# A change to a kernel

A Trainium2 kernel in raw Bass. Each change is traced through the code before it is run; then its result is given, and at the end why.

## The inputs

From the reference program:

~~~python
kernel_name = 'mk_rec_standalone_d1_rec_r8_16dac0'
~~~

The reference program's inputs, by name, type and shape:

~~~text
r_keys: float32 [512, 1024, 64]
r_queries: float32 [512, 64]
L0_rec_W_att: float32 [64, 64]
L0_rec_gru_Wx: float32 [64, 192]
L0_rec_gru_Wh: float32 [64, 192]
L0_rec_gru_b_in: float32 [192]
L0_rec_gru_b_rec: float32 [192]
L0_rec_agru_Wx: float32 [64, 128]
L0_rec_agru_Wh: float32 [64, 128]
L0_rec_agru_b: float32 [128]
~~~

## The kernel

This version passes the check below. Parts that the changes do not touch are left out, as marked.

~~~python
from contextlib import ExitStack
import concourse.bass as bass
from concourse import mybir
F32 = mybir.dt.float32
BF16 = mybir.dt.bfloat16
ALU = mybir.AluOpType
ACT = mybir.ActivationFunctionType
AX_X = mybir.AxisListType.X
P = 128
CHUNK = 4
BODY = 2 * CHUNK
def recurrent_attention_kernel(nc, keys_t, queries_t, weight_columns, bias_columns, agru_b_row, out):
    n_chunks, _, chunk_cols = keys_t.shape
    U = weight_columns.shape[0]
    COLS = chunk_cols // CHUNK
    T = n_chunks * CHUNK
    GC = COLS // 2
    GROUPS = (0, 1)
    HALVES = P // U
    TM = T // P
    BM = HALVES * COLS // P
    assert HALVES == 2 and GC == P and T % BODY == 0
    BODIES = T // BODY
    ROW0 = BODY
    PAIRS, ONES = 32 // BODY, 16 // BODY
    outs_dram = nc.dram_tensor("gru_outputs", (BODIES, 2, P, CHUNK, COLS), F32).ap()
    logits_dram = nc.dram_tensor("logits", (T + ROW0, HALVES, COLS), F32).ap()
    attn_dram = nc.dram_tensor("attention", (HALVES, T, COLS), F32).ap()
# ... lines 29 to 31 left out
    with ExitStack() as ctx:
        def sb(name, shape, dtype=F32):
            return ctx.enter_context(nc.sbuf_tensor(name, shape, dtype))
        def bank(name):
            return ctx.enter_context(nc.psum_tensor(name, [P, 512], F32))
        def sem(name):
            return ctx.enter_context(nc.semaphore(name))
        def sems(name):
            return [sem(f"{name}_{'ab'[g]}") for g in GROUPS]
        weights = sb("weights", [P, 11, U])
        GX_Z, GX_R, GX_H, GH_Z, GH_R, GH_H, AX_R, AX_C, AH_R, AH_C, ATT = range(11)
        BIASES = 6
        B_R, B_Z, B_RH, B_XH, B_AR, B_AC = range(BIASES)
# ... lines 45 to 56 left out
        r_gate = sb("r_gate", [P, 2, GC])
        z_gate = sb("z_gate", [P, 2, GC])
        z_rest = sb("z_rest", [P, 2, GC])
        gated = sb("gated", [P, 2, GC])
        kept = sb("kept", [P, 2, GC])
# ... lines 62 to 67 left out
        attn_rest = sb("attn_rest", [P, 2, COLS])
        a_new = sb("a_new", [P, 2, COLS])
        a_kept = sb("a_kept", [P, 2, COLS])
        state = sb("state", [P, 2, COLS])
        r_bank = [bank(f"r_bank_{'ab'[g]}") for g in GROUPS]
        z_bank = [bank(f"z_bank_{'ab'[g]}") for g in GROUPS]
        c_bank = [bank(f"c_bank_{'ab'[g]}") for g in GROUPS]
# ... lines 75 to 80 left out
        x_loaded = [sem("x_loaded_0"), sem("x_loaded_1")]
        x_used = sem("x_used")
        h_ready, r_summed, rh_summed, z_summed = sems("h_ready"), sems("r_summed"), sems("rh_summed"), sems("z_summed")
        x_summed = sems("x_summed")
        r_ready, z_ready, zr_ready = sems("r_ready"), sems("z_ready"), sems("z_rest_ready")
        gated_ready, cand_ready, new_ready = sems("gated_ready"), sems("cand_ready"), sems("new_ready")
        kept_ready, prod_ready = sems("kept_ready"), sems("prod_ready")
        outs_stored = [sem("outs_stored_0"), sem("outs_stored_1")]
        logits_summed, logits_copied, logits_stored = sem("logits_summed"), sem("logits_copied"), sem("logits_stored")
# ... lines 90 to 92 left out
        back, back_copied, back_copied_late = sem("back"), sem("back_copied"), sem("back_copied_late")
        attn_stored = [sem("attn_stored_first"), sem("attn_stored_rest")]
        a_loaded = [sem("a_loaded_0"), sem("a_loaded_1")]
        ax_summed, ar_summed, rc_summed = sems("ax_summed"), sems("ar_summed"), sems("rc_summed")
        ar_ready, rest_ready = sems("ar_ready"), sem("rest_ready")
        agated_ready, acand_ready, anew_ready = sems("agated_ready"), sems("acand_ready"), sems("anew_ready")
        s_ready, akept_ready = sems("s_ready"), sems("akept_ready")
        out_stored, table_loaded = sem("out_stored"), sem("table_loaded")
        def gcols(g):
            return slice(g * GC, (g + 1) * GC)
        def lanes(half):
            return slice(half * U, (half + 1) * U)
        def h_at(s):
            s = s % BODY
            return h[:, s // CHUNK, s % CHUNK, :]
        def x_at(s):
            s = s % BODY
            return x[:, s // CHUNK, s % CHUNK, :]
        def attn_at(s):
            return attn[:, s // CHUNK, s % CHUNK, :]
        N_WEIGHT_DMAS = HALVES + 1
        N_TURN = TM * BM
        PER_COPY = 4
        N_COPY = N_TURN // PER_COPY
        assert TM == 2 * PER_COPY and BM == 4
        def turn_bank(n):
            return (r_bank + z_bank)[n % 4]
        block = ctx.enter_context(nc.Block())
        @block.sync
        def _(sp):
            def load_x(dram, k, b):
                for half in range(HALVES):
                    rows = lanes(half)
                    src = (dram[k, b, rows] if isinstance(k, int)
                           else dram[bass.ds(k, 1), b, rows].rearrange("a p s c -> (a p) s c"))
                    sp.dma_start(x[lanes(1 - half), b], src).then_inc(x_loaded[b], 16)
            def store_outs(k, b):
                for g in GROUPS:
                    sp.wait_ge(h_ready[g], k * BODY + (CHUNK * (b + 1) + 1))
                dst = (outs_dram[k, b] if isinstance(k, int)
                       else outs_dram[bass.ds(k, 1), b].rearrange("a p s c -> (a p) s c"))
                sp.dma_start(dst, h[:, b]).then_inc(outs_stored[b], 16)
            def store_logits(k):
                sp.wait_ge(logits_copied, k * BODY + BODY)
                for half in range(HALVES):
                    dst = (logit_bodies[k, half] if isinstance(k, int)
                           else logit_bodies[bass.ds(k, 1), half].rearrange("a i c -> (a i) c"))
                    sp.dma_start(dst, logit_rows[half * U:half * U + BODY, :]).then_inc(logits_stored, 16)
            def load_attn(k, b):
                for half in range(HALVES):
                    src = (attn_bodies[k, b, half].rearrange("(a s) c -> a s c", a=1) if isinstance(k, int)
                           else attn_bodies[bass.ds(k, 1), b, half])
                    sp.dma_start(attn[lanes(half), b],
                                 src.broadcast_to((U, CHUNK, COLS))).then_inc(a_loaded[b], 16)
# ... lines 147 to 162 left out
            with sp.Fori(0, BODIES - 1) as k:
# ... lines 164 to 167 left out
                store_logits(k)
            sp.wait_ge(x_loaded[0], 32 * BODIES)
            sp.sem_inc(x_loaded[0], 32)
            def load_rows(m0, m1, part):
                for half in range(HALVES):
                    sp.dma_start(time_rows[:, m0:m1, half * COLS:(half + 1) * COLS],
                                 logits_dram[ROW0 + m0 * P:ROW0 + m1 * P, half].rearrange("(m p) c -> p m c", p=P)
                                 ).then_inc(rows_loaded[part], 16)
            EARLY = (ROW0 + (TM - 1) * P) // BODY
            sp.wait_ge(logits_stored, 32 * (EARLY + 1))
# ... lines 178 to 181 left out
            store_logits(BODIES)
            sp.wait_ge(logits_stored, 32 * (BODIES + 2))
            load_rows(TM - 1, TM, 1)
            for b in range(2):
                sp.wait_ge(outs_stored[b], 16 * (BODIES + 1))
            sp.wait_ge(x_used, T)
            sp.wait_ge(x_summed[0], T + 1)
            for b in range(2):
                load_x(outs_dram, 0, b)
            for half in range(HALVES):
                sp.wait_ge(back_copied, (half + 1) * BM // HALVES)
                sp.wait_ge(back_copied_late, (half + 1) * BM // HALVES)
                for m0, m1, part in ((0, 1, 0), (1, TM, 1)):
                    sp.dma_start(attn_dram[half, m0 * P:m1 * P].rearrange("(m p) c -> p m c", p=P),
                                 time_rows[:, m0:m1, half * COLS:(half + 1) * COLS]).then_inc(attn_stored[part], 16)
            sp.wait_ge(attn_stored[0], 16 * HALVES)
            for b in range(2):
                load_attn(0, b)
            sp.wait_ge(attn_stored[1], 16 * HALVES)
            with sp.Fori(0, BODIES - 1) as k:
                for b in range(2):
                    sp.wait_ge(x_used, k * BODY + (T + CHUNK * (b + 1)))
                    load_x(outs_dram, k + 1, b)
                    for g in GROUPS:
                        sp.wait_ge(anew_ready[g], k * BODY + (CHUNK * (b + 1) + 1))
                    sp.wait_ge(rest_ready, k * BODY + (CHUNK * (b + 1) + 1))
                    load_attn(k + 1, b)
            sp.wait_ge(x_loaded[0], 32 * (2 * BODIES + 1))
            sp.sem_inc(x_loaded[0], 32)
            for g in GROUPS:
                sp.wait_ge(s_ready[g], T + 1)
            sp.dma_start(out, state[:, (T - 1) % 2, :]).then_inc(out_stored, 16)
            sp.wait_ge(out_stored, 16)
        @block.gpsimd
        def _(pool):
            nc.gpsimd.memset(ident[:], 0.0).then_inc(id_zeroed, 1)
            pool.wait_ge(id_zeroed, 1)
            nc.gpsimd.affine_select(out=ident[:], in_=ident[:], compare_op=ALU.not_equal, fill=1.0, base=0,
                                    pattern=[[-1, P]], channel_multiplier=1).then_inc(id_ready, 1)
            for g in GROUPS:
                pool.sem_inc(kept_ready[g], 1)
                pool.sem_inc(prod_ready[g], 1)
                nc.gpsimd.memset(a_kept[:, 1, gcols(g)], 0.0).then_inc(akept_ready[g], 1)
            pool.wait_ge(qw_ready, 1)
            def product(s, g):
                nc.gpsimd.tensor_tensor(prod[:, (s - 1) % BODY, gcols(g)], h_at(s - 1)[:, gcols(g)], qw[:, gcols(g)],
                                        ALU.mult).then_inc(prod_ready[g], 1)
            with pool.Fori(0, T, BODY) as t0:
                for s in range(BODY):
                    due = t0 + (s + 2)
                    if s % 4 == 0:
                        summed = t0 + (s + 5)
                    for g in GROUPS:
                        pool.wait_ge(z_ready[g], due)
                        nc.gpsimd.tensor_tensor(kept[:, g], z_gate[:, g], h_at(s - 1)[:, gcols(g)],
                                                ALU.mult).then_inc(kept_ready[g], 1)
                        if g == 0 and s % 4 == 0:
                            pool.wait_ge(logits_summed, summed)
                        product(s, g)
            for g in GROUPS:
                pool.wait_ge(h_ready[g], T + 1)
                product(BODY, g)
            with pool.Fori(0, T, BODY) as t0:
                soon = t0 + 1
                for s in range(BODY):
                    due, soon = soon, t0 + (s + 2)
                    for g in GROUPS:
                        pool.wait_ge(anew_ready[g], due)
                        nc.gpsimd.tensor_tensor(state[:, (s - 1) % 2, gcols(g)], a_new[:, (s - 1) % 2, gcols(g)],
                                                a_kept[:, (s - 1) % 2, gcols(g)], ALU.add).then_inc(s_ready[g], 1)
                        pool.wait_ge(s_ready[g], due)
                        if g == 0:
                            pool.wait_ge(rest_ready, soon)
                        nc.gpsimd.tensor_tensor(a_kept[:, s % 2, gcols(g)], attn_rest[:, s % 2, gcols(g)],
                                                state[:, (s - 1) % 2, gcols(g)], ALU.mult).then_inc(akept_ready[g], 1)
            for g in GROUPS:
                pool.wait_ge(anew_ready[g], T + 1)
                pool.wait_ge(akept_ready[g], T + 1)
                nc.gpsimd.tensor_tensor(state[:, (T - 1) % 2, gcols(g)], a_new[:, (T - 1) % 2, gcols(g)],
                                        a_kept[:, (T - 1) % 2, gcols(g)], ALU.add).then_inc(s_ready[g], 1)
        @block.scalar
        def _(act):
            for g in GROUPS:
                for q in (r_ready[g], z_ready[g], zr_ready[g], ar_ready[g]):
                    act.sem_inc(q, 1)
            act.sem_inc(rest_ready, 1)
            act.wait_ge(consts_ready, 3)
            nc.scalar.activation(r_gate[:, 0, 0:1], prod[:, BODY - 2, 0:1], ACT.Sigmoid).then_inc(table_loaded, 1)
            act.wait_ge(table_loaded, 1)
            def copy_logits(t0):
                act.wait_ge(logits_summed, t0 + (BODY + 2))
                act.wait_ge(logits_stored, t0 * PAIRS + 32)
                nc.scalar.activation(logit_rows[:], logit_bank[:, 0:COLS], ACT.Copy).then_inc(logits_copied, BODY)
            with act.Fori(0, T, BODY) as t0:
                for s in range(BODY):
                    if s == 2:
                        copy_logits(t0)
                    due = t0 + (s + 2)
                    for g in GROUPS:
                        act.wait_ge(r_summed[g], due)
                        nc.scalar.activation(r_gate[:, g], r_bank[g][:, 0:GC], ACT.Sigmoid).then_inc(r_ready[g], 1)
                        act.wait_ge(z_summed[g], due)
                        nc.scalar.activation(z_gate[:, g], z_bank[g][:, 0:GC], ACT.Sigmoid).then_inc(z_ready[g], 1)
                        nc.scalar.activation(z_rest[:, g], z_bank[g][:, 0:GC], ACT.Sigmoid,
                                             scale=-1.0).then_inc(zr_ready[g], 1)
            copy_logits(T)
            for m in range(BM):
                act.wait_ge(stat_ready, m + 1)
                nc.scalar.activation(batch_rows[:, m], batch_rows[:, m], ACT.Exp, bias=softmax_stat[:, 1, m:m + 1],
                                     accum_out=softmax_stat[:, 2, m:m + 1]).then_inc(exp_ready, 1)
            nc.scalar.activation(r_gate[:, 0, 0:1], prod[:, BODY - 2, 0:1], ACT.Sigmoid).then_inc(table_loaded, 1)
            act.wait_ge(table_loaded, 2)
            for m in range(BM):
                act.wait_ge(back, 2 * m + 2)
                nc.scalar.activation(time_rows[:, PER_COPY:, m * P:(m + 1) * P],
                                     turn_bank(2 * m + 1)[:].rearrange("p (k c) -> p k c", k=PER_COPY),
                                     ACT.Copy).then_inc(back_copied_late, 1)
            with act.Fori(0, T, BODY) as t0:
                pairs = t0 * PAIRS + 32
                for s in range(BODY):
                    due = t0 + (s + 2)
                    if s % CHUNK == 0:
                        act.wait_ge(a_loaded[s // CHUNK], pairs)
                    nc.scalar.activation(attn_rest[:, s % 2], attn_at(s), ACT.Copy, bias=1.0,
                                         scale=-1.0).then_inc(rest_ready, 1)
                    for g in GROUPS:
                        act.wait_ge(ar_summed[g], due)
                        nc.scalar.activation(r_gate[:, g], r_bank[g][:, 0:GC], ACT.Sigmoid).then_inc(ar_ready[g], 1)
        @block.vector
        def _(dve):
            nc.vector.memset(bias_w[:], 0.0).then_inc(split_done, 1)
            nc.vector.memset(ones[:], 1.0).then_inc(consts_ready, 1)
# ... lines 314 to 320 left out
            nc.vector.tensor_copy(bias_sum[:, B_RH], bias_raw[:, 5])
            nc.vector.tensor_copy(bias_sum[:, B_XH], bias_raw[:, 2]).then_inc(split_done, 1)
            dve.wait_ge(split_done, 2)
            nc.vector.tensor_copy(bias_part[:, 0], bias_sum[:]).then_inc(split_done, 1)
# ... lines 325 to 332 left out
            dve.wait_ge(qw_summed, 1)
            nc.vector.tensor_copy(qw[:], logit_bank[:, 0:COLS]).then_inc(qw_ready, 1)
            for g in GROUPS:
                for q in (gated_ready[g], cand_ready[g], new_ready[g], agated_ready[g], acand_ready[g]):
                    dve.sem_inc(q, 1)
                nc.vector.memset(h_at(-1)[:, gcols(g)], 0.0).then_inc(h_ready[g], 1)
                nc.vector.memset(a_new[:, 1, gcols(g)], 0.0).then_inc(anew_ready[g], 1)
            def vec_parts(g):
                return vec_bank[:, g * GC:(g + 1) * GC], vec_bank[:, (2 + g) * GC:(3 + g) * GC]
            def gru_gated(due, s, g):
                dve.wait_ge(r_ready[g], due)
                dve.wait_ge(rh_summed[g], due)
                nc.vector.tensor_tensor(gated[:, g], c_bank[g][:, 0:GC], r_gate[:, g], ALU.mult).then_inc(gated_ready[g], 1)
            def gru_cand(due, s, g):
                cand, new = vec_parts(g)
                dve.wait_ge(gated_ready[g], due)
                nc.vector.tensor_tensor(cand, c_bank[g][:, GC:2 * GC], gated[:, g], ALU.add).then_inc(cand_ready[g], 1)
            def gru_new(due, s, g):
                cand, new = vec_parts(g)
                dve.wait_ge(cand_ready[g], due)
                dve.wait_ge(zr_ready[g], due)
                nc.vector.scalar_tensor_tensor(new, cand, 0.0, z_rest[:, g], ALU.max, ALU.mult).then_inc(new_ready[g], 1)
            def gru_h(due, stored, s, g):
                cand, new = vec_parts(g)
                dve.wait_ge(new_ready[g], due)
                dve.wait_ge(kept_ready[g], due)
                if g == 0 and s % CHUNK == 0:
                    dve.wait_ge(outs_stored[s // CHUNK], stored)
                nc.vector.tensor_tensor(h_at(s)[:, gcols(g)], new, kept[:, g], ALU.add).then_inc(h_ready[g], 1)
            with dve.Fori(0, T, BODY) as t0:
                stored = t0 * ONES + 16
                for s in range(BODY):
                    due = t0 + (s + 2)
                    for g in GROUPS:
                        gru_gated(due, s, g)
                    for g in GROUPS:
                        gru_cand(due, s, g)
                    for g in GROUPS:
                        gru_new(due, s, g)
                    for g in GROUPS:
                        gru_h(due, stored, s, g)
            for n in range(N_COPY):
                part, m = n // BM, n % BM
# ... lines 376 to 378 left out
                if part == 1:
# ... lines 380 to 382 left out
                    nc.vector.tensor_scalar(softmax_stat[:, 1, m:m + 1], softmax_stat[:, 0, m:m + 1], -1.0, None,
                                            ALU.mult).then_inc(stat_ready, 1)
            for m in range(BM):
                dve.wait_ge(exp_ready, m + 1)
                nc.vector.reciprocal(softmax_stat[:, 3, m:m + 1], softmax_stat[:, 2, m:m + 1]).then_inc(stat_ready, 1)
                dve.wait_ge(stat_ready, BM + m + 1)
                nc.vector.tensor_scalar(batch_rows[:, m], batch_rows[:, m], softmax_stat[:, 3, m:m + 1], None,
                                        ALU.mult).then_inc(probs_ready, 1)
            for m in range(BM):
                dve.wait_ge(back, 2 * m + 1)
# ... lines 393 to 395 left out
            def agru_gated(due, s, g):
                dve.wait_ge(ar_ready[g], due)
                dve.wait_ge(rc_summed[g], due)
                nc.vector.tensor_tensor(gated[:, g], c_bank[g][:, 0:GC], r_gate[:, g],
                                        ALU.mult).then_inc(agated_ready[g], 1)
            def agru_cand(due, s, g):
                cand, _ = vec_parts(g)
                dve.wait_ge(agated_ready[g], due)
                nc.vector.tensor_tensor(cand, z_bank[g][:, 0:GC], gated[:, g], ALU.add).then_inc(acand_ready[g], 1)
            def agru_new(due, pairs, s, g):
                cand, _ = vec_parts(g)
                dve.wait_ge(acand_ready[g], due)
                if g == 0 and s % CHUNK == 0:
                    dve.wait_ge(a_loaded[s // CHUNK], pairs)
                nc.vector.scalar_tensor_tensor(a_new[:, s % 2, gcols(g)], cand, 0.0, attn_at(s)[:, gcols(g)],
                                               ALU.max, ALU.mult).then_inc(anew_ready[g], 1)
            with dve.Fori(0, T, BODY) as t0:
                pairs = t0 * PAIRS + 32
                for s in range(BODY):
                    due = t0 + (s + 2)
                    for g in GROUPS:
                        agru_gated(due, s, g)
                    for g in GROUPS:
                        agru_cand(due, s, g)
                    for g in GROUPS:
                        agru_new(due, pairs, s, g)
        @block.tensor
        def _(pe):
            def own(dst, w, moving, start, stop):
                for half in range(HALVES):
                    last = nc.tensor.matmul(dst[lanes(half)], weights[lanes(half), w], moving[lanes(half)],
                                            start=start, stop=stop, skip_group_check=True)
                return last
            def from_x(dst, w, moving):
                for half in range(HALVES):
                    last = nc.tensor.matmul(dst[lanes(half)], weights[lanes(1 - half), w], moving[lanes(1 - half)],
                                            start=True, stop=False, skip_group_check=True)
                return last
            def add_bias(dst, part, stop=False):
                for half in range(HALVES):
                    last = nc.tensor.matmul(dst[lanes(half)], bias_w[lanes(1 - half), part], ones[lanes(1 - half)],
                                            start=False, stop=stop, skip_group_check=True)
                return last
            def alone():
                pe.wait_ge(consts_ready, 3)
            counts = [pe.alloc_register(f"pe_count_{i}") for i in range(4)]
            def count(i, base, more):
                pe.reg_add(counts[i], base, more)
                return counts[i]
            pe.wait_ge(w_loaded, 16 * N_WEIGHT_DMAS)
            own(logit_bank[:, 0:COLS], ATT, q_t[:], True, True).then_inc(qw_summed, 1)
            for g in GROUPS:
                for q in (r_summed[g], rh_summed[g], z_summed[g], ar_summed[g], rc_summed[g]):
                    pe.sem_inc(q, 1)
            pe.wait_ge(qw_ready, 1)
            pe.sem_inc(logits_summed, BODY)
            pe.wait_ge(consts_ready, 3)
            pe.wait_ge(bias_loaded, 16 * 3 * HALVES)
            def gru_x_r(g, s):
                from_x(r_bank[g][:, 0:GC], GX_R, x_at(s)[:, gcols(g)])
                add_bias(r_bank[g][:, 0:GC], B_R)
            def gru_x_z(g, s):
                from_x(z_bank[g][:, 0:GC], GX_Z, x_at(s)[:, gcols(g)])
                add_bias(z_bank[g][:, 0:GC], B_Z)
            def gru_x_h(g, s):
                last = from_x(c_bank[g][:, GC:2 * GC], GX_H, x_at(s)[:, gcols(g)])
                add_bias(c_bank[g][:, GC:2 * GC], B_XH)
                add_bias(c_bank[g][:, 0:GC], B_RH).then_inc(x_summed[g], 1)
                return last
            def logit(i, g, last):
                for half in range(HALVES):
                    mm = nc.tensor.matmul(logit_bank[lanes(half), gcols(g)],
                                          row_sum[lanes(half), BODY - 1 - i:BODY - 1 - i + U],
                                          prod[lanes(half), i, gcols(g)],
                                          start=(i == 0 and g == 0), stop=last, skip_group_check=True)
                return mm
            pe.wait_ge(x_loaded[0], 32)
            gru_x_r(0, 0)
            gru_x_z(0, 0)
            gru_x_h(0, 0)
            with pe.Fori(0, T, BODY) as t0:
                soon, full = count(0, t0, 1), count(2, t0, BODY)
                for s in range(BODY):
                    due, soon = soon, count((s + 1) % 2, t0, s + 2)
                    for g in GROUPS:
                        hs = h_at(s - 1)[:, gcols(g)]
                        o, n, due_o = 1 - g, s + g, (due, soon)[g]
                        alone()
                        pe.wait_ge(h_ready[g], due)
                        pe.wait_ge(x_summed[g], due)
                        own(r_bank[g][:, 0:GC], GH_R, hs, False, True).then_inc(r_summed[g], 1)
                        next_chunk = g == 1 and n % CHUNK == 0
                        if next_chunk:
                            loads = count(3, t0 * PAIRS, (n // BODY + 1) * 32)
                        alone()
                        if next_chunk:
                            pe.wait_ge(x_loaded[n // CHUNK % 2], loads)
                        pe.wait_ge(r_ready[o], due_o)
                        gru_x_r(o, n)
                        own(c_bank[g][:, 0:GC], GH_H, hs, False, True).then_inc(rh_summed[g], 1)
                        alone()
                        pe.wait_ge(zr_ready[o], due_o)
                        gru_x_z(o, n)
                        own(z_bank[g][:, 0:GC], GH_Z, hs, False, True).then_inc(z_summed[g], 1)
                        alone()
                        pe.wait_ge(cand_ready[o], due_o)
                        last = gru_x_h(o, n)
                        if g == 0 and s % CHUNK == CHUNK - 1:
                            last.then_inc(x_used, CHUNK)
                        alone()
                        pe.wait_ge(prod_ready[g], due)
# ... lines 507 to 515 left out
                    mm = logit(i, g, i == BODY - 1)
                mm.then_inc(logits_summed, 1)
            pe.wait_ge(id_ready, 1)
            pe.wait_ge(x_summed[0], T + 1)
            for g in GROUPS:
                pe.wait_ge(zr_ready[g], T + 1)
            for n in range(N_COPY):
                part, m = n // BM, n % BM
                if m == 0:
                    pe.wait_ge(rows_loaded[part], 16 * HALVES)
                if n >= 4:
                    pe.wait_ge(turned_copied, n - 3)
                for k in range(PER_COPY):
                    last = nc.tensor.transpose(turn_bank(n)[:, k * P:(k + 1) * P],
                                               time_rows[:, part * PER_COPY + k, m * P:(m + 1) * P], ident[:])
                last.then_inc(turned, 1)
            for n in range(N_COPY):
                m, part = n // 2, n % 2
                pe.wait_ge(probs_ready, m + 1)
                if n >= 4:
                    pe.wait_ge((back_copied, back_copied_late)[part], m - 1)
                for k in range(PER_COPY):
                    last = nc.tensor.transpose(turn_bank(n)[:, k * P:(k + 1) * P],
                                               batch_rows[:, m, (part * PER_COPY + k) * P:(part * PER_COPY + k + 1) * P],
                                               ident[:])
                last.then_inc(back, 1)
            pe.wait_ge(back_copied, BM)
            pe.wait_ge(back_copied_late, BM)
            def agru_x_r(g, s):
                from_x(r_bank[g][:, 0:GC], AX_R, x_at(s)[:, gcols(g)])
                add_bias(r_bank[g][:, 0:GC], B_AR).then_inc(ax_summed[g], 1)
            def agru_x_c(g, s):
                last = from_x(z_bank[g][:, 0:GC], AX_C, x_at(s)[:, gcols(g)])
                add_bias(z_bank[g][:, 0:GC], B_AC, True).then_inc(ax_summed[g], 1)
                return last
            def from_kept(g, s):
                return a_kept[:, (s - 1) % 2, gcols(g)]
            pe.wait_ge(x_loaded[0], 32 * (BODIES + 2))
            agru_x_r(0, 0)
            agru_x_c(0, 0)
            pe.wait_ge(akept_ready[0], 1)
            own(c_bank[0][:, 0:GC], AH_C, from_kept(0, 0), True, False)
            pe.wait_ge(ax_summed[0], 2)
            own(r_bank[0][:, 0:GC], AH_R, from_kept(0, 0), False, False)
            with pe.Fori(0, T, BODY) as t0:
                soon = count(0, t0, 1)
                for s in range(BODY):
                    due, soon = soon, count((s + 1) % 2, t0, s + 2)
                    for g in GROUPS:
                        ns = a_new[:, (s - 1) % 2, gcols(g)]
                        o, n, due_o = 1 - g, s + g, (due, soon)[g]
                        twice = count(2, t0 * 2, 2 * (n + 1))
                        alone()
                        pe.wait_ge(anew_ready[g], due)
                        own(r_bank[g][:, 0:GC], AH_R, ns, False, True).then_inc(ar_summed[g], 1)
                        next_chunk = g == 1 and n % CHUNK == 0
                        if next_chunk:
                            loads = count(3, t0 * PAIRS, 32 * (BODIES + 1 + 2 * (n // BODY)))
                        alone()
                        if next_chunk:
                            pe.wait_ge(x_loaded[n // CHUNK % 2], loads)
                        pe.wait_ge(ar_ready[o], due_o)
                        agru_x_r(o, n)
                        own(c_bank[g][:, 0:GC], AH_C, ns, False, True).then_inc(rc_summed[g], 1)
                        alone()
                        pe.wait_ge(acand_ready[o], due_o)
                        last = agru_x_c(o, n)
                        if g == 0 and s % CHUNK == CHUNK - 1:
                            last.then_inc(x_used, CHUNK)
                        alone()
                        pe.wait_ge(akept_ready[o], due_o)
                        own(c_bank[o][:, 0:GC], AH_C, from_kept(o, n), True, False)
                        alone()
                        pe.wait_ge(ax_summed[o], twice)
                        own(r_bank[o][:, 0:GC], AH_R, from_kept(o, n), False, False)
def kernel(r_keys, r_queries, L0_rec_W_att, L0_rec_gru_Wx, L0_rec_gru_Wh, L0_rec_gru_b_in, L0_rec_gru_b_rec,
           L0_rec_agru_Wx, L0_rec_agru_Wh, L0_rec_agru_b):
    import numpy as np
    import concourse.bacc as bacc
    from concourse.bass_utils import run_bass_kernel_spmd
    B, T, E = r_keys.shape
    half = B // 2
    keys = np.asarray(r_keys).reshape(2, half, T // CHUNK, CHUNK, E)
    arrays = {
        "keys_t": keys.transpose(2, 0, 4, 3, 1).reshape(T // CHUNK, 2 * E, CHUNK * half),
        "queries_t": np.asarray(r_queries).reshape(2, half, -1).transpose(0, 2, 1).reshape(-1, half),
        "weight_columns": np.concatenate([np.asarray(w) for w in (
            L0_rec_gru_Wx, L0_rec_gru_Wh, L0_rec_agru_Wx, L0_rec_agru_Wh, np.asarray(L0_rec_W_att).T)], axis=1),
        "bias_columns": np.concatenate([np.asarray(b).reshape(-1, E) for b in (
            L0_rec_gru_b_in, L0_rec_gru_b_rec, L0_rec_agru_b)]).T,
        "agru_b_row": np.tile(np.asarray(L0_rec_agru_b).reshape(1, 2, 1, E), (1, 1, 2, 1)).reshape(1, 2, 2 * E),
    }
    arrays = {k: np.ascontiguousarray(v) for k, v in arrays.items()}
    nc = bacc.Bacc("TRN2", target_bir_lowering=False, num_devices=1)
    args = [nc.dram_tensor(f"in_{k}", v.shape, F32, kind="ExternalInput").ap() for k, v in arrays.items()]
    out = nc.dram_tensor("out_state", (2 * E, half), F32, kind="ExternalOutput").ap()
    recurrent_attention_kernel(nc, *args, out)
    r = run_bass_kernel_spmd(nc, [{f"in_{k}": v for k, v in arrays.items()}], core_ids=[0])
    state = r.results[0]["out_state"]
    return np.ascontiguousarray(state.reshape(2, E, half).transpose(0, 2, 1).reshape(B, E))
~~~

## The check

Each version is built for the chip and then run in the instruction-level simulator with its race detector on. The run must end, and the outputs must be finite and agree with the reference within bounds. A version can fail by a data race, a semaphore race, a deadlock, NaN or inf, wrong values, a read of memory that it has not written, or a refusal by the build. The simulator fills memory that was never written with NaN and refuses most reads of bytes that still belong to an earlier tile.

## Change 1, to the kernel above

~~~diff
--- before.py
+++ after.py
@@ -38,6 +38,9 @@
             return ctx.enter_context(nc.semaphore(name))
         def sems(name):
             return [sem(f"{name}_{'ab'[g]}") for g in GROUPS]
+        PARTS = ((0, slice(0, GC // 2)), (1, slice(GC // 2, GC)))
+        def part_sems(name):
+            return [[sem(f"{name}_{'ab'[g]}{part}") for part, _ in PARTS] for g in GROUPS]
         weights = sb("weights", [P, 11, U])
         GX_Z, GX_R, GX_H, GH_Z, GH_R, GH_H, AX_R, AX_C, AH_R, AH_C, ATT = range(11)
         BIASES = 6
@@ -81,9 +84,9 @@
         x_loaded = [sem("x_loaded_0"), sem("x_loaded_1")]
         x_used = sem("x_used")
         h_ready, r_summed, rh_summed, z_summed = sems("h_ready"), sems("r_summed"), sems("rh_summed"), sems("z_summed")
-        x_summed = sems("x_summed")
+        xr_summed, xz_summed, xh_summed = sems("xr_summed"), sems("xz_summed"), sems("xh_summed")
         r_ready, z_ready, zr_ready = sems("r_ready"), sems("z_ready"), sems("z_rest_ready")
-        gated_ready, cand_ready, new_ready = sems("gated_ready"), sems("cand_ready"), sems("new_ready")
+        gated_ready, cand_ready, new_ready = part_sems("gated_ready"), part_sems("cand_ready"), part_sems("new_ready")
         kept_ready, prod_ready = sems("kept_ready"), sems("prod_ready")
         outs_stored = [sem("outs_stored_0"), sem("outs_stored_1")]
         logits_summed, logits_copied, logits_stored = sem("logits_summed"), sem("logits_copied"), sem("logits_stored")
@@ -93,13 +96,18 @@
         back, back_copied, back_copied_late = sem("back"), sem("back_copied"), sem("back_copied_late")
         attn_stored = [sem("attn_stored_first"), sem("attn_stored_rest")]
         a_loaded = [sem("a_loaded_0"), sem("a_loaded_1")]
-        ax_summed, ar_summed, rc_summed = sems("ax_summed"), sems("ar_summed"), sems("rc_summed")
+        axr_summed, axc_summed, ar_summed, rc_summed = (
+            sems(name) for name in ("axr_summed", "axc_summed", "ar_summed", "rc_summed"))
         ar_ready, rest_ready = sems("ar_ready"), sem("rest_ready")
-        agated_ready, acand_ready, anew_ready = sems("agated_ready"), sems("acand_ready"), sems("anew_ready")
+        agated_ready, acand_ready, anew_ready = part_sems("agated_ready"), part_sems("acand_ready"), sems("anew_ready")
         s_ready, akept_ready = sems("s_ready"), sems("akept_ready")
         out_stored, table_loaded = sem("out_stored"), sem("table_loaded")
         def gcols(g):
             return slice(g * GC, (g + 1) * GC)
+        def hid_part(g):
+            return c_bank[g][:, 0:GC]
+        def inp_part(g):
+            return c_bank[g][:, GC:2 * GC]
         def lanes(half):
             return slice(half * U, (half + 1) * U)
         def h_at(s):
@@ -185,7 +193,7 @@
             for b in range(2):
                 sp.wait_ge(outs_stored[b], 16 * (BODIES + 1))
             sp.wait_ge(x_used, T)
-            sp.wait_ge(x_summed[0], T + 1)
+            sp.wait_ge(xh_summed[0], T + 2)
             for b in range(2):
                 load_x(outs_dram, 0, b)
             for half in range(HALVES):
@@ -206,8 +214,9 @@
                         sp.wait_ge(anew_ready[g], k * BODY + (CHUNK * (b + 1) + 1))
                     sp.wait_ge(rest_ready, k * BODY + (CHUNK * (b + 1) + 1))
                     load_attn(k + 1, b)
-            sp.wait_ge(x_loaded[0], 32 * (2 * BODIES + 1))
-            sp.sem_inc(x_loaded[0], 32)
+            for loaded, count in ((x_loaded[0], 2 * BODIES + 1), (a_loaded[0], BODIES)):
+                sp.wait_ge(loaded, 32 * count)
+                sp.sem_inc(loaded, 32)
             for g in GROUPS:
                 sp.wait_ge(s_ready[g], T + 1)
             sp.dma_start(out, state[:, (T - 1) % 2, :]).then_inc(out_stored, 16)
@@ -296,17 +305,22 @@
                 nc.scalar.activation(time_rows[:, PER_COPY:, m * P:(m + 1) * P],
                                      turn_bank(2 * m + 1)[:].rearrange("p (k c) -> p k c", k=PER_COPY),
                                      ACT.Copy).then_inc(back_copied_late, 1)
+            def rest(s):
+                nc.scalar.activation(attn_rest[:, s % 2], attn_at(s % BODY), ACT.Copy, bias=1.0,
+                                     scale=-1.0).then_inc(rest_ready, 1)
+            act.wait_ge(a_loaded[0], 32)
+            rest(0)
             with act.Fori(0, T, BODY) as t0:
-                pairs = t0 * PAIRS + 32
-                for s in range(BODY):
-                    due = t0 + (s + 2)
-                    if s % CHUNK == 0:
-                        act.wait_ge(a_loaded[s // CHUNK], pairs)
-                    nc.scalar.activation(attn_rest[:, s % 2], attn_at(s), ACT.Copy, bias=1.0,
-                                         scale=-1.0).then_inc(rest_ready, 1)
+                for s in range(BODY):
+                    done, due = t0 + (s + 1), t0 + (s + 2)
                     for g in GROUPS:
                         act.wait_ge(ar_summed[g], due)
                         nc.scalar.activation(r_gate[:, g], r_bank[g][:, 0:GC], ACT.Sigmoid).then_inc(ar_ready[g], 1)
+                        if g == 0:
+                            act.wait_ge(akept_ready[1], done)
+                            if (s + 1) % CHUNK == 0:
+                                act.wait_ge(a_loaded[(s + 1) // CHUNK % 2], t0 * PAIRS + 32 * (1 + (s + 1) // BODY))
+                            rest(s + 1)
         @block.vector
         def _(dve):
             nc.vector.memset(bias_w[:], 0.0).then_inc(split_done, 1)
@@ -333,7 +347,7 @@
             dve.wait_ge(qw_summed, 1)
             nc.vector.tensor_copy(qw[:], logit_bank[:, 0:COLS]).then_inc(qw_ready, 1)
             for g in GROUPS:
-                for q in (gated_ready[g], cand_ready[g], new_ready[g], agated_ready[g], acand_ready[g]):
+                for q in (*gated_ready[g], *cand_ready[g], *new_ready[g], *agated_ready[g], *acand_ready[g]):
                     dve.sem_inc(q, 1)
                 nc.vector.memset(h_at(-1)[:, gcols(g)], 0.0).then_inc(h_ready[g], 1)
                 nc.vector.memset(a_new[:, 1, gcols(g)], 0.0).then_inc(anew_ready[g], 1)
@@ -342,34 +356,43 @@
             def gru_gated(due, s, g):
                 dve.wait_ge(r_ready[g], due)
                 dve.wait_ge(rh_summed[g], due)
-                nc.vector.tensor_tensor(gated[:, g], c_bank[g][:, 0:GC], r_gate[:, g], ALU.mult).then_inc(gated_ready[g], 1)
+                for part, c in PARTS:
+                    nc.vector.tensor_tensor(gated[:, g, c], hid_part(g)[:, c], r_gate[:, g, c],
+                                            ALU.mult).then_inc(gated_ready[g][part], 1)
             def gru_cand(due, s, g):
-                cand, new = vec_parts(g)
-                dve.wait_ge(gated_ready[g], due)
-                nc.vector.tensor_tensor(cand, c_bank[g][:, GC:2 * GC], gated[:, g], ALU.add).then_inc(cand_ready[g], 1)
+                cand, _ = vec_parts(g)
+                for part, c in PARTS:
+                    dve.wait_ge(gated_ready[g][part], due)
+                    if part == 0:
+                        dve.wait_ge(xh_summed[g], due)
+                    nc.vector.tensor_tensor(cand[:, c], inp_part(g)[:, c], gated[:, g, c],
+                                            ALU.add).then_inc(cand_ready[g][part], 1)
             def gru_new(due, s, g):
                 cand, new = vec_parts(g)
-                dve.wait_ge(cand_ready[g], due)
-                dve.wait_ge(zr_ready[g], due)
-                nc.vector.scalar_tensor_tensor(new, cand, 0.0, z_rest[:, g], ALU.max, ALU.mult).then_inc(new_ready[g], 1)
+                for part, c in PARTS:
+                    dve.wait_ge(cand_ready[g][part], due)
+                    if part == 0:
+                        dve.wait_ge(zr_ready[g], due)
+                    nc.vector.scalar_tensor_tensor(new[:, c], cand[:, c], 0.0, z_rest[:, g, c],
+                                                   ALU.max, ALU.mult).then_inc(new_ready[g][part], 1)
             def gru_h(due, stored, s, g):
-                cand, new = vec_parts(g)
-                dve.wait_ge(new_ready[g], due)
-                dve.wait_ge(kept_ready[g], due)
-                if g == 0 and s % CHUNK == 0:
-                    dve.wait_ge(outs_stored[s // CHUNK], stored)
-                nc.vector.tensor_tensor(h_at(s)[:, gcols(g)], new, kept[:, g], ALU.add).then_inc(h_ready[g], 1)
+                _, new = vec_parts(g)
+                for part, c in PARTS:
+                    dve.wait_ge(new_ready[g][part], due)
+                    if part == 0:
+                        dve.wait_ge(kept_ready[g], due)
+                        if g == 0 and s % CHUNK == 0:
+                            dve.wait_ge(outs_stored[s // CHUNK], stored)
+                    last = nc.vector.tensor_tensor(h_at(s)[:, gcols(g)][:, c], new[:, c], kept[:, g, c], ALU.add)
+                last.then_inc(h_ready[g], 1)
             with dve.Fori(0, T, BODY) as t0:
                 stored = t0 * ONES + 16
                 for s in range(BODY):
                     due = t0 + (s + 2)
                     for g in GROUPS:
                         gru_gated(due, s, g)
-                    for g in GROUPS:
                         gru_cand(due, s, g)
-                    for g in GROUPS:
                         gru_new(due, s, g)
-                    for g in GROUPS:
                         gru_h(due, stored, s, g)
             for n in range(N_COPY):
                 part, m = n // BM, n % BM
@@ -396,28 +419,33 @@
             def agru_gated(due, s, g):
                 dve.wait_ge(ar_ready[g], due)
                 dve.wait_ge(rc_summed[g], due)
-                nc.vector.tensor_tensor(gated[:, g], c_bank[g][:, 0:GC], r_gate[:, g],
-                                        ALU.mult).then_inc(agated_ready[g], 1)
+                for part, c in PARTS:
+                    nc.vector.tensor_tensor(gated[:, g, c], c_bank[g][:, c], r_gate[:, g, c],
+                                            ALU.mult).then_inc(agated_ready[g][part], 1)
             def agru_cand(due, s, g):
                 cand, _ = vec_parts(g)
-                dve.wait_ge(agated_ready[g], due)
-                nc.vector.tensor_tensor(cand, z_bank[g][:, 0:GC], gated[:, g], ALU.add).then_inc(acand_ready[g], 1)
+                for part, c in PARTS:
+                    dve.wait_ge(agated_ready[g][part], due)
+                    if part == 0:
+                        dve.wait_ge(axc_summed[g], due)
+                    nc.vector.tensor_tensor(cand[:, c], z_bank[g][:, c], gated[:, g, c],
+                                            ALU.add).then_inc(acand_ready[g][part], 1)
             def agru_new(due, pairs, s, g):
                 cand, _ = vec_parts(g)
-                dve.wait_ge(acand_ready[g], due)
-                if g == 0 and s % CHUNK == 0:
-                    dve.wait_ge(a_loaded[s // CHUNK], pairs)
-                nc.vector.scalar_tensor_tensor(a_new[:, s % 2, gcols(g)], cand, 0.0, attn_at(s)[:, gcols(g)],
-                                               ALU.max, ALU.mult).then_inc(anew_ready[g], 1)
+                for part, c in PARTS:
+                    dve.wait_ge(acand_ready[g][part], due)
+                    if part == 0 and g == 0 and s % CHUNK == 0:
+                        dve.wait_ge(a_loaded[s // CHUNK], pairs)
+                    last = nc.vector.scalar_tensor_tensor(a_new[:, s % 2, gcols(g)][:, c], cand[:, c], 0.0,
+                                                          attn_at(s)[:, gcols(g)][:, c], ALU.max, ALU.mult)
+                last.then_inc(anew_ready[g], 1)
             with dve.Fori(0, T, BODY) as t0:
                 pairs = t0 * PAIRS + 32
                 for s in range(BODY):
                     due = t0 + (s + 2)
                     for g in GROUPS:
                         agru_gated(due, s, g)
-                    for g in GROUPS:
                         agru_cand(due, s, g)
-                    for g in GROUPS:
                         agru_new(due, pairs, s, g)
         @block.tensor
         def _(pe):
@@ -426,10 +454,10 @@
                     last = nc.tensor.matmul(dst[lanes(half)], weights[lanes(half), w], moving[lanes(half)],
                                             start=start, stop=stop, skip_group_check=True)
                 return last
-            def from_x(dst, w, moving):
+            def from_x(dst, w, moving, start):
                 for half in range(HALVES):
                     last = nc.tensor.matmul(dst[lanes(half)], weights[lanes(1 - half), w], moving[lanes(1 - half)],
-                                            start=True, stop=False, skip_group_check=True)
+                                            start=start, stop=False, skip_group_check=True)
                 return last
             def add_bias(dst, part, stop=False):
                 for half in range(HALVES):
@@ -445,22 +473,22 @@
             pe.wait_ge(w_loaded, 16 * N_WEIGHT_DMAS)
             own(logit_bank[:, 0:COLS], ATT, q_t[:], True, True).then_inc(qw_summed, 1)
             for g in GROUPS:
-                for q in (r_summed[g], rh_summed[g], z_summed[g], ar_summed[g], rc_summed[g]):
+                for q in (r_summed[g], rh_summed[g], z_summed[g], xh_summed[g], ar_summed[g], rc_summed[g], axc_summed[g]):
                     pe.sem_inc(q, 1)
             pe.wait_ge(qw_ready, 1)
             pe.sem_inc(logits_summed, BODY)
             pe.wait_ge(consts_ready, 3)
             pe.wait_ge(bias_loaded, 16 * 3 * HALVES)
             def gru_x_r(g, s):
-                from_x(r_bank[g][:, 0:GC], GX_R, x_at(s)[:, gcols(g)])
-                add_bias(r_bank[g][:, 0:GC], B_R)
+                from_x(r_bank[g][:, 0:GC], GX_R, x_at(s)[:, gcols(g)], True)
+                add_bias(r_bank[g][:, 0:GC], B_R).then_inc(xr_summed[g], 1)
             def gru_x_z(g, s):
-                from_x(z_bank[g][:, 0:GC], GX_Z, x_at(s)[:, gcols(g)])
-                add_bias(z_bank[g][:, 0:GC], B_Z)
+                from_x(z_bank[g][:, 0:GC], GX_Z, x_at(s)[:, gcols(g)], True)
+                add_bias(z_bank[g][:, 0:GC], B_Z).then_inc(xz_summed[g], 1)
             def gru_x_h(g, s):
-                last = from_x(c_bank[g][:, GC:2 * GC], GX_H, x_at(s)[:, gcols(g)])
-                add_bias(c_bank[g][:, GC:2 * GC], B_XH)
-                add_bias(c_bank[g][:, 0:GC], B_RH).then_inc(x_summed[g], 1)
+                last = from_x(inp_part(g), GX_H, x_at(s)[:, gcols(g)], True)
+                add_bias(inp_part(g), B_XH)
+                add_bias(hid_part(g), B_RH).then_inc(xh_summed[g], 1)
                 return last
             def logit(i, g, last):
                 for half in range(HALVES):
@@ -482,7 +510,7 @@
                         o, n, due_o = 1 - g, s + g, (due, soon)[g]
                         alone()
                         pe.wait_ge(h_ready[g], due)
-                        pe.wait_ge(x_summed[g], due)
+                        pe.wait_ge(xr_summed[g], due)
                         own(r_bank[g][:, 0:GC], GH_R, hs, False, True).then_inc(r_summed[g], 1)
                         next_chunk = g == 1 and n % CHUNK == 0
                         if next_chunk:
@@ -492,13 +520,17 @@
                             pe.wait_ge(x_loaded[n // CHUNK % 2], loads)
                         pe.wait_ge(r_ready[o], due_o)
                         gru_x_r(o, n)
-                        own(c_bank[g][:, 0:GC], GH_H, hs, False, True).then_inc(rh_summed[g], 1)
+                        alone()
+                        pe.wait_ge(xz_summed[g], due)
+                        own(z_bank[g][:, 0:GC], GH_Z, hs, False, True).then_inc(z_summed[g], 1)
                         alone()
                         pe.wait_ge(zr_ready[o], due_o)
                         gru_x_z(o, n)
-                        own(z_bank[g][:, 0:GC], GH_Z, hs, False, True).then_inc(z_summed[g], 1)
-                        alone()
-                        pe.wait_ge(cand_ready[o], due_o)
+                        alone()
+                        pe.wait_ge(xh_summed[g], soon)
+                        own(hid_part(g), GH_H, hs, False, True).then_inc(rh_summed[g], 1)
+                        alone()
+                        pe.wait_ge(cand_ready[o][1], due_o)
                         last = gru_x_h(o, n)
                         if g == 0 and s % CHUNK == CHUNK - 1:
                             last.then_inc(x_used, CHUNK)
@@ -516,7 +548,7 @@
                     mm = logit(i, g, i == BODY - 1)
                 mm.then_inc(logits_summed, 1)
             pe.wait_ge(id_ready, 1)
-            pe.wait_ge(x_summed[0], T + 1)
+            pe.wait_ge(xh_summed[0], T + 2)
             for g in GROUPS:
                 pe.wait_ge(zr_ready[g], T + 1)
             for n in range(N_COPY):
@@ -542,11 +574,11 @@
             pe.wait_ge(back_copied, BM)
             pe.wait_ge(back_copied_late, BM)
             def agru_x_r(g, s):
-                from_x(r_bank[g][:, 0:GC], AX_R, x_at(s)[:, gcols(g)])
-                add_bias(r_bank[g][:, 0:GC], B_AR).then_inc(ax_summed[g], 1)
+                from_x(r_bank[g][:, 0:GC], AX_R, x_at(s)[:, gcols(g)], True)
+                add_bias(r_bank[g][:, 0:GC], B_AR).then_inc(axr_summed[g], 1)
             def agru_x_c(g, s):
-                last = from_x(z_bank[g][:, 0:GC], AX_C, x_at(s)[:, gcols(g)])
-                add_bias(z_bank[g][:, 0:GC], B_AC, True).then_inc(ax_summed[g], 1)
+                last = from_x(z_bank[g][:, 0:GC], AX_C, x_at(s)[:, gcols(g)], True)
+                add_bias(z_bank[g][:, 0:GC], B_AC, stop=True).then_inc(axc_summed[g], 1)
                 return last
             def from_kept(g, s):
                 return a_kept[:, (s - 1) % 2, gcols(g)]
@@ -555,7 +587,7 @@
             agru_x_c(0, 0)
             pe.wait_ge(akept_ready[0], 1)
             own(c_bank[0][:, 0:GC], AH_C, from_kept(0, 0), True, False)
-            pe.wait_ge(ax_summed[0], 2)
+            pe.wait_ge(axr_summed[0], 1)
             own(r_bank[0][:, 0:GC], AH_R, from_kept(0, 0), False, False)
             with pe.Fori(0, T, BODY) as t0:
                 soon = count(0, t0, 1)
@@ -564,7 +596,6 @@
                     for g in GROUPS:
                         ns = a_new[:, (s - 1) % 2, gcols(g)]
                         o, n, due_o = 1 - g, s + g, (due, soon)[g]
-                        twice = count(2, t0 * 2, 2 * (n + 1))
                         alone()
                         pe.wait_ge(anew_ready[g], due)
                         own(r_bank[g][:, 0:GC], AH_R, ns, False, True).then_inc(ar_summed[g], 1)
@@ -578,7 +609,7 @@
                         agru_x_r(o, n)
                         own(c_bank[g][:, 0:GC], AH_C, ns, False, True).then_inc(rc_summed[g], 1)
                         alone()
-                        pe.wait_ge(acand_ready[o], due_o)
+                        pe.wait_ge(acand_ready[o][1], due_o)
                         last = agru_x_c(o, n)
                         if g == 0 and s % CHUNK == CHUNK - 1:
                             last.then_inc(x_used, CHUNK)
@@ -586,7 +617,7 @@
                         pe.wait_ge(akept_ready[o], due_o)
                         own(c_bank[o][:, 0:GC], AH_C, from_kept(o, n), True, False)
                         alone()
-                        pe.wait_ge(ax_summed[o], twice)
+                        pe.wait_ge(axr_summed[o], due_o)
                         own(r_bank[o][:, 0:GC], AH_R, from_kept(o, n), False, False)
 def kernel(r_keys, r_queries, L0_rec_W_att, L0_rec_gru_Wx, L0_rec_gru_Wh, L0_rec_gru_b_in, L0_rec_gru_b_rec,
            L0_rec_agru_Wx, L0_rec_agru_Wh, L0_rec_agru_b):
~~~

### Trace

1. Hunks in order.
 - `PARTS`, `part_sems`: two 64-column halves of a 128-column group, with one semaphore per group and half.
 - Semaphores: `x_summed` becomes `xr_summed`, `xz_summed`, `xh_summed`; `ax_summed` becomes `axr_summed`, `axc_summed`; gated, cand, new, agated and acand are per part.
 - `hid_part`, `inp_part`: columns 0:128 and 128:256 of `c_bank[g]`.
 - SP: waits `xh_summed[0]` at T+2; adds 32 to `a_loaded[0]` at the end.
 - ACT: `rest(s+1)` now runs a step ahead, gated by `akept_ready[1]` and `a_loaded`.
 - DVE: each stage is split in two; each group runs its whole chain before the other.
 - PE: `from_x` takes `start`; the GRU order is now r, z, h; waits are per gate; `twice` is removed.

2. Operands and names. `hid_part(g)[:, c]` and `z_bank[g][:, c]` lie inside columns 0:128. `gated[:, g, c]` and `a_new[:, s % 2, gcols(g)][:, c]` are 64-wide unit-step slices. Each DVE instruction still has at most one PSUM tensor input: `cand` with `z_rest`, `new` with `kept`, `inp_part` with `gated`. Every visible `from_x` call passes `start`. Semaphores grow by 10 for the parts, 4 for x and 2 for ax, 16 in all; the full list is not printed, but the visible names stay below the 256 on the core, of which some are reserved. Lines 507 to 515 are unseen, as are others, and are not guessed at.

3. GRU counts on PE. `xh_summed[g]` starts at 1 by `pe.sem_inc`; `gru_x_h(0, 0)` takes group 0 to 2. At s=0, g=0, `pe.wait_ge(xh_summed[g], soon)` asks 2 and has 2. `gru_x_h(1, 0)` then takes group 1 to 2, which g=1 asks. At s=5 of the first body both asks are 7: group 0 has 1+1+5 and group 1 has 1+6. At the end group 0 holds 1+1+T = T+2, which the SP and PE waits ask. `xr_summed` and `xz_summed` have no start value: group 0 is 1 before the loop and `due` is 1; group 1 gets its 1 during g=0. All reachable, and none is reachable early.

4. Do PE writes from different row tiles meet in one bank? `from_x` and `add_bias` use rows `lanes(1 - half)`, `own` uses `lanes(half)`. The Trainium skill's page on PSUM says different row tiles may not access one bank at the same time. r: `own` waits `xr_summed[g]`. z: `own` waits `xz_summed[g]`. h: `own` waits `xh_summed[g]`, incremented by the last `add_bias(hid_part(g), B_RH)`. In the other direction, `gru_x_r(o, n)` waits `r_ready[o]`, z waits `zr_ready[o]`, h waits `cand_ready[o][1]`, each downstream of the previous `own`. The separate semaphores cover each pair that the single one covered.

5. Accumulation bits in `c_bank`. `from_x(inp_part(g), ..., True)` clears the bank over its quadrants; `add_bias(hid_part)` with start=False then overwrites, and `own(hid_part)` adds. The late h product has no start, so it clears no accumulation bits of the bank.

6. Is waiting on part 1 alone enough before `gru_x_h(o, n)` rewrites `c_bank[o]`? Cand part 1 follows cand part 0 on DVE, and each waits its own `gated_ready` part, so both reads of the hidden half and the first input read come earlier. The skill states ScalarE/VectorE queues are strict FIFO; part 0 of cand also had to finish before the next dependent stage. Values: `cand_ready` starts at 1; at g=0 `due_o` is s+1 (group 1, step s-1), at g=1 it is s+2 (group 0, step s). No PE write meets a DVE read in `c_bank`.

7. DVE read-after-write. The skill warns that the drain does not protect a dependent read. gated to cand waits `gated_ready[g][part]`, cand to new waits `cand_ready[g][part]`, new to h waits `new_ready[g][part]`; `kept` and `z_rest` waits sit at part 0, before part 1 in the queue. `h_ready` is on the second half only; both halves write one queue in order. `outs_stored` is waited at g=0, part 0, still ahead of all writes of that step.

8. Does running group 0's chain first close a cycle? `gru_h(0, s)` needs `kept_ready[0]` = s+2, so `z_ready[0]`, so `z_summed[0]`, which PE issues in the g=0 part of step s before its `cand_ready[1][1]` wait of value s+1. That is group 1's step s-1, already ahead in DVE order. At g=1 PE needs `cand_ready[0][1]` = s+2, whose inputs came in g=0 or earlier. No cycle among these.

9. AGRU counts. `axr_summed[0]` is 1 before the loop, matching the prologue wait; at s=0, g=0, group 1 reaches 1 with `due_o`=1; at g=1 group 0 reaches 2 with `soon`=2. `axc_summed` starts at 1, so the x product of step s gives s+2, DVE's `due`. Dropping `twice` removes only the wait on the candidate input; `r_bank` needs x_r alone, and `z_bank` has no `own`.

10. `rest` ahead of time: can it overwrite `attn_rest` still in use? `rest(s+1)` writes slot (s+1)%2, last read by Pool at step s-1. `akept_ready[1]` starts at 1 and step s-1 brings it to s+1, which is `done`. Group 0's product precedes group 1's on the same partitions in Pool, each core being FIFO. s=0: `done`=1, the memset, and slot 1 is fresh. Closed by `act.wait_ge(akept_ready[1], done)`.

11. `attn` loads. PAIRS is 4, so a body is 32. s=3 asks `a_loaded[1]` for 32(k+1); s=7 asks `a_loaded[0]` for 32(k+2). At the last body that is 32(BODIES+1): loads give 32·BODIES and SP adds 32 after waiting for exactly that. `rest(T)` then reads old, written data. Reloads wait `rest_ready` at 8k+4(b+1)+1; `rest(s)` leaves s+2, so all four reads of the chunk are in.

12. Could ACT's early wait hang? At step s it needs Pool's step s-1 for group 1, which needs `rest(s-1)` (issued at step s-2) and a_new of step s-2. At s=7 the chunk 0 reload needs only steps through 3 and `x_used` through 4. For the last body SP's loop has ended at counts already met. Pool's step s wants `rest_ready` s+2, supplied at ACT's step s-1.

13. Handover between phases. `xh_summed[0]` at T+2 covers the surplus x_r, x_z and x_h for n=T before `turn_bank` reuses banks and before x is reloaded. `c_bank[1]`'s last DVE reads precede `back_copied` on DVE, which PE awaits.

14. Weighing. No certain or possible fault remains on the printed lines. The riskiest new access is `rest(s+1)` overwriting `attn_rest` early, closed by the `akept_ready[1]` wait, with the surplus last trip fed by SP's `sem_inc` on `a_loaded[0]`. The forecast is a pass.

Verdict before the run: it passes the check (chance of passing: 86 in 100).

### Result

The version passed the check. It also gave the right result on a Trainium2 chip.

## Why change 1 passed

A near version failed with a data race:

~~~text
PsumBankConflict: PSUM bank conflict (core 0): Activation READ(z_bank_a) and the earlier PE WRITE(z_bank_a) both use PSUM bank 2, partitions 0-31, and nothing orders them: the earlier instruction is PE instruction #31 and engine Activation is only synchronized with PE instructions through #24.
Prior Instruction I-1423 :  PE Matmult out=[dt.float32@z_bank_a_set+128:[[512, 64], [1, 128]]] in=[dt.float32@h_set+1792:[[2048, 64], [1, 128]], dt.float32@weights_set+320:[[704, 64], [1, 64]]] start_tensor_calc=False stop_tensor_calc=True tile_size=(64, 64) tile_position=(0, 0) 
[cut]
~~~

From that version to this one (the hunks that bear on the fault; 3 others are left out):

~~~diff
--- before.py
+++ after.py
@@ -106,5 +106,7 @@
             return slice(g * GC, (g + 1) * GC)
         def hid_part(g):
-            return z_bank[g][:, GC:2 * GC]
+            return c_bank[g][:, 0:GC]
+        def inp_part(g):
+            return c_bank[g][:, GC:2 * GC]
         def lanes(half):
             return slice(half * U, (half + 1) * U)
@@ -479,13 +481,13 @@
             pe.wait_ge(bias_loaded, 16 * 3 * HALVES)
             def gru_x_r(g, s):
-                from_x(r_bank[g][:, 0:GC], GX_R, x_at(s)[:, gcols(g)])
+                from_x(r_bank[g][:, 0:GC], GX_R, x_at(s)[:, gcols(g)], True)
                 add_bias(r_bank[g][:, 0:GC], B_R).then_inc(xr_summed[g], 1)
             def gru_x_z(g, s):
-                from_x(z_bank[g][:, 0:GC], GX_Z, x_at(s)[:, gcols(g)])
-                add_bias(z_bank[g][:, 0:GC], B_Z)
-                add_bias(hid_part(g), B_RH).then_inc(xz_summed[g], 1)
+                from_x(z_bank[g][:, 0:GC], GX_Z, x_at(s)[:, gcols(g)], True)
+                add_bias(z_bank[g][:, 0:GC], B_Z).then_inc(xz_summed[g], 1)
             def gru_x_h(g, s):
-                last = from_x(c_bank[g][:, 0:GC], GX_H, x_at(s)[:, gcols(g)])
-                add_bias(c_bank[g][:, 0:GC], B_XH, True).then_inc(xh_summed[g], 1)
+                last = from_x(inp_part(g), GX_H, x_at(s)[:, gcols(g)], True)
+                add_bias(inp_part(g), B_XH)
+                add_bias(hid_part(g), B_RH).then_inc(xh_summed[g], 1)
                 return last
             def logit(i, g, last):
@@ -524,6 +526,7 @@
                         alone()
                         pe.wait_ge(zr_ready[o], due_o)
-                        pe.wait_ge(gated_ready[o][1], due_o)
                         gru_x_z(o, n)
+                        alone()
+                        pe.wait_ge(xh_summed[g], soon)
                         own(hid_part(g), GH_H, hs, False, True).then_inc(rh_summed[g], 1)
                         alone()
~~~

The easiest place to break was the bank that holds the hidden product. `own(hid_part(g), GH_H, ...)` is issued after `own(z_bank[g][:, 0:GC], GH_Z, ...).then_inc(z_summed[g], 1)`, and that increment lets ScalarE start its two sigmoid reads of `z_bank[g]`. Nothing later makes PE wait for those reads before it issues the hidden product.

The near version returned `z_bank[g][:, GC:2 * GC]` from `hid_part`. The message shows exactly that write: `z_bank_a_set+128` with `weights_set+320`, which is index 5 × 64, `GH_H`. An Activation read of `z_bank_a` is unordered with it. The columns are disjoint but the bank and quadrant are shared, and the Trainium skill's PSUM page says two engines may not access one bank and quadrant at once.

Here `return c_bank[g][:, 0:GC]` puts the product in a bank that ScalarE does not read in the printed lines. VectorE reads it behind `rh_summed[g]`. PE waits `xh_summed[g]` at `soon` before the product, because the bias rows moved into `gru_x_h`, and `cand_ready[o][1]` before rewriting the bank. This version also gave the right result on the chip; the near version on a chip: not run. The rule comes from the message and the skill page.

The trace in hindsight. Steps 4 and 6 decide it: PE's next writes to `z_bank` wait for `zr_ready[o]`, and every `c_bank` write is ordered with VectorE's reads. The near version's pair, ScalarE reading z while PE adds the hidden product, was never posed as its own question.

Recounted and right: 10+4+2 = 16 semaphores, `xh_summed` 7 at s=5 and T+2 at the end, `done` = s+1, `a_loaded[0]` 32(BODIES+1).

In step 6 the remark on the next dependent stage orders nothing for PE, since `gru_new` follows cand part 1; the in-order queue carries it. Step 13 rests on a left-out line, the increment of `back_copied`. The pass settles the doubts on early `rest` and on deadlock for this run.

To carry over. When a PSUM accumulator moves to another bank or is issued later, list every engine that reads or writes any column of that bank and quadrant, and find what orders each access with the new write. A semaphore incremented before the write releases readers into it, unless another wait orders their reads with the write.
